# A change to a kernel

A Trainium2 kernel in Tile for eight cores. Each change is traced through the code before it is run; then its result is given, and at the end why.

## The inputs

From the reference program:

~~~python
kernel_name = 'mk_prb_d1_jaxref_r4_9bbe10'
~~~

The reference program's inputs, by name, type and shape, before any split over the cores:

~~~text
L0_attn_x: bfloat16 [2, 2048, 512]
L0_attn_Wq: bfloat16 [512, 512]
L0_attn_bq: bfloat16 [512]
L0_attn_Wk: bfloat16 [512, 64]
L0_attn_bk: bfloat16 [64]
L0_attn_Wv: bfloat16 [512, 64]
L0_attn_bv: bfloat16 [64]
L0_attn_Wo: bfloat16 [512, 512]
L0_attn_bo: bfloat16 [512]
L0_ffn_gate_w: bfloat16 [512, 8]
L0_ffn_w_gate: bfloat16 [8, 512, 352]
L0_ffn_w_up: bfloat16 [8, 512, 352]
L0_ffn_w_down: bfloat16 [8, 352, 512]
L0_ffn_sw_gate: bfloat16 [512, 704]
L0_ffn_sw_up: bfloat16 [512, 704]
L0_ffn_sw_down: bfloat16 [704, 512]
~~~

## The kernel

This version passes the check below. Parts that the changes do not touch are left out, as marked.

~~~python
import numpy as np
import ml_dtypes
import concourse.bass as bass
import concourse.tile as tile
from concourse import mybir
from concourse.libnrt import PhysicalAddress, get_dma_mask_from_physical, logical_to_physical_core_id
BF = mybir.dt.bfloat16
F32 = mybir.dt.float32
U32 = mybir.dt.uint32
ALU = mybir.AluOpType
ACTF = mybir.ActivationFunctionType
AX = mybir.AxisListType
GROUPS = [list(range(8))]
CAP = 96
NE = 8
D = 512
HT = [(0, 128), (128, 128), (256, 96)]
ST_T = [(0, 128), (128, 128), (256, 128), (384, 128), (512, 96), (608, 96)]
SHIFT = 60.0
SHIFT0 = 40.0
TORD = (3, 0, 1, 2)
NWARM = 26
# ... lines 23 to 28 stand in the diff
    bf = ml_dtypes.bfloat16
    ident = np.eye(128, dtype=np.float32)
    p = np.arange(128)
    ustrict = (p[:, None] < p[None, :]).astype(np.float32)
    ones = np.ones((128, 128), np.float32)
    tri = np.where(p[None, :] <= p[:, None], 0.0, NEG).astype(np.float32)
    bm = np.where((p[None, :] % 32) <= (p[:, None] % 32), NEG, 0.0).astype(np.float32)
    c = np.concatenate([ident, ustrict, ones, tri, bm], axis=1).astype(bf)
    a = np.zeros((4, 128, 128), np.float32)
    for j in range(4):
        for q in range(128):
            jj, ii = q // 32, q % 32
            r = ii if jj > j else ii - 1
            if r >= 0:
                a[j, r::32, q] = 1.0
    a = a.astype(bf)
# ... lines 45 to 58 stand in the diff
    with es:
        cp = es.enter_context(tc.sbuf_pool(name="consts", bufs=1))
        wk = es.enter_context(tc.sbuf_pool(name="work", bufs=2))
        dram = es.enter_context(tc.tile_pool(name="dram", bufs=1, space=bass.MemoryType.DRAM))
        one = es.enter_context(tc.sbuf_pool(name="one", bufs=1))
        ps = es.enter_context(tc.psum_pool(name="ps", bufs=2))
        psS = es.enter_context(tc.psum_pool(name="psS", bufs=5))
        psO = es.enter_context(tc.psum_pool(name="psO", bufs=1))
        def ct(shape, dt, name):
            return cp.tile(shape, dt, name=name)
        ordered = [False]
        def mmul(*a, **k):
            m = nc.tensor.matmul(*a, **k)
            if ordered[0]:
                tc.keep_in_program_order(m)
            return m
        def act(*a, **k):
            m = nc.scalar.activation(*a, **k)
            if ordered[0] and PINACT:
                tc.keep_in_program_order(m)
            return m
        def ptr(*a, **k):
            m = nc.tensor.transpose(*a, **k)
            if ordered[0]:
                tc.keep_in_program_order(m)
            return m
        pid_sp = nc.sync.partition_id()
        j_sp = nc.sync.snap(pid_sp % 4, min_val=0, max_val=3)
        warm = ct([128, 2], F32, "warm")
        nc.vector.memset(warm[:], 0.0)
        nc.scalar.activation(warm[:, 1:2], warm[:, 0:1], ACTF.Exp)
        pid_dve = nc.vector.partition_id()
        b4_dve = nc.vector.snap((pid_dve // 4) * 4, min_val=0, max_val=4)
        probe = ct([128, 16], F32, "probe")
        nc.vector.memset(probe[:], 0.0)
        nc.vector.tensor_copy(probe[:, 15:16], probe[:, bass.ds(b4_dve, 1)])
        xt = ct([128, 4, D], BF, "xt")
        xv = x[0].rearrange("(i j) d -> i j d", j=4)
        for t in TORD:
            nc.sync.dma_start(
                out=xt[:, t, :],
                in_=xv[128 * t : 128 * t + 128, bass.ds(j_sp, 1), :].rearrange("p o d -> p (o d)"),
# ... lines 101 to 103 left out
        ident, ustr, ones, tri, bmask = (cm[:, 128 * i : 128 * i + 128] for i in range(5))
# ... lines 105 to 112 left out
        wq = one.tile([128, 4, D], BF, name="wq", tag="wqQm")
        nc.sync.dma_start(out=wq[:], in_=ins["L0_attn_Wq"].rearrange("(k p) n -> p k n", p=128))
        gw = ct([128, 4, NE], BF, "gw")
        nc.sync.dma_start(out=gw[:], in_=ins["L0_ffn_gate_w"].rearrange("(k p) n -> p k n", p=128))
        base = ct([128, 16], F32, "base")
        nc.sync.dma_start(out=base[:], in_=base_d[:, :])
        amask = ct([128, 128], BF, "amask")
        lastl = nc.sync.dma_start(out=amask[:], in_=a_d[bass.ds(j_sp, 1), :, :].rearrange("o p n -> (o p) n"))
# ... lines 121 to 126 left out
        xn = ct([128, 4, D], BF, "xn")
        xnT = ct([128, 4, 512], BF, "xnT")
        xT = one.tile([128, 4, 512], BF, name="xT", tag="xTHs")
        pw = psO.tile([128, 512], F32, name="pw", tag="po")
        for i in range(NWARM):
            nc.tensor.matmul(pw[:, 128 * (i % 4) : 128 * (i % 4) + 128], ident, ident, start=True, stop=True)
        def transp1(s, dst, t, eng, keep=0):
            pt = ps.tile([128, 4, 128], BF, name="pt", tag="A")
            for k in range(4):
                nc.tensor.transpose(pt[:, k, :], s[:, t, 128 * k : 128 * k + 128], ident)
            for i in range(keep):
                tc.keep_in_program_order(
                    nc.tensor.matmul(pw[:, 128 * (i % 4) : 128 * (i % 4) + 128], ident, ident, start=True, stop=True))
            if eng is nc.scalar:
                nc.scalar.copy(dst[:, :, 128 * t : 128 * t + 128], pt[:])
            else:
                eng.tensor_copy(dst[:, :, 128 * t : 128 * t + 128], pt[:])
        pqf = {}
        def project_q(lo, n):
            nb_ = max(1, n // 128)
            qe = wk.tile([128, 4, n], BF, name=f"Qe{lo}", tag="P", bufs=3)
            if n == 128:
                pq = psS.tile([128, 4, 128], F32, name="pq", tag="S")
# ... lines 150 to 153 left out
                for g in range(4):
                    nc.scalar.activation(qe[:, g, :], pq[:, g, :], ACTF.Identity, bias=bq[:, g : g + 1])
            else:
                for g in range(4):
                    pq = psS.tile([128, n], F32, name="pq", tag="S")
# ... lines 159 to 161 left out
                    nc.scalar.activation(qe[:, g, :], pq[:], ACTF.Identity, bias=bq[:, g : g + 1])
            return qe
        Q4 = ct([128, 16, 512], BF, "Q4")
        Q4v = Q4[:].rearrange("p (g h) q -> p g h q", h=4)
        for t in TORD:
# ... lines 167 to 170 left out
            nc.vector.tensor_scalar(xn[:, t, :], xt[:, t, :], mv[:, t, 0:1], rstd[:, t : t + 1],
                                    ALU.subtract, ALU.mult)
            transp1(xn, xnT, t, nc.scalar, 4)
        kvown = ct([128, 512], BF, "kvown")
        pkv = psS.tile([128, 512], F32, name="pkv", tag="S")
        for k in range(4):
            nc.tensor.matmul(pkv[:], wkv[:, k, :], xnT[:, k, :], start=k == 0, stop=k == 3)
        nc.vector.tensor_scalar(kvown[:], pkv[:], bkv[:, 0:1], None, ALU.add)
        KVall = ct([128, 8, 512], BF, "KVall")
        coll = []
        with tc.collective(replica_groups=GROUPS, shared_outs=[KVall[:]], sems=1) as cc:
            (recv,) = cc.sems
            cc.remote_dma_broadcast_einops(KVall[:], kvown[:], remote_sem=recv, repeat="R p f -> S p R f")
            cc.wait_inc(recv, 16, acquire=[KVall[:]])
        Qe3 = project_q(384, 128)
        for hh in range(4):
            for r in range(4):
                if r == 3:
                    nc.scalar.copy(Q4v[32 * r : 32 * r + 32, :, hh, 384:512], Qe3[32 * hh : 32 * hh + 32, :, :])
                else:
                    nc.vector.tensor_copy(Q4v[32 * r : 32 * r + 32, :, hh, 384:512], Qe3[32 * hh : 32 * hh + 32, :, :])
        for t in range(4):
            transp1(xt, xT, t, nc.scalar)
        pcs = ps.tile([128, NE], F32, name="pcs", tag="A")
        for k in range(4):
            nc.tensor.matmul(pcs[:], ones, gw[:, k, :], start=k == 0, stop=k == 3)
        cs = ct([128, NE], F32, "cs")
        nc.scalar.copy(cs[:], pcs[:])
        plg = ps.tile([128, 4, NE], F32, name="plg", tag="A")
# ... lines 200 to 208 left out
        with tc.issue_after(lastw.ins):
            for hh in range(4):
                for r in range(4):
                    lastw2 = nc.sync.dma_start(out=Q4v[32 * r : 32 * r + 32, :, hh, 0:384],
                                               in_=Qe[32 * hh : 32 * hh + 32, :, :])
        swd = ct([128, 6, D], BF, "swd")
        wo = ct([128, 4, D], BF, "wo")
        bo = ct([128, D], BF, "bo")
        wg = ct([128, NE, 4, 352], BF, "wg")
        wu = ct([128, NE, 4, 352], BF, "wu")
        wd = ct([128, NE, 3, D], BF, "wd")
        with tc.issue_after(lastw2.ins):
            nc.sync.dma_start(out=swd[:, 0:4, :], in_=ins["L0_ffn_sw_down"][0:512, :].rearrange("(k p) n -> p k n", p=128))
            nc.sync.dma_start(out=swd[0:96, 4:6, :], in_=ins["L0_ffn_sw_down"][512:704, :].rearrange("(k p) n -> p k n", p=96))
            nc.sync.dma_start(out=bo[:], in_=ins["L0_attn_bo"].rearrange("(o n) -> o n", o=1).to_broadcast([128, D]))
            for e in range(NE):
                nc.sync.dma_start(out=wg[:, e, :, :], in_=ins["L0_ffn_w_gate"][e].rearrange("(k p) n -> p k n", p=128))
                nc.sync.dma_start(out=wu[:, e, :, :], in_=ins["L0_ffn_w_up"][e].rearrange("(k p) n -> p k n", p=128))
                nc.sync.dma_start(out=wd[:, e, 0:2, :], in_=ins["L0_ffn_w_down"][e, 0:256, :].rearrange("(k p) n -> p k n", p=128))
                nc.sync.dma_start(out=wd[0:96, e, 2, :], in_=ins["L0_ffn_w_down"][e, 256:352, :])
                if e == 0:
                    nc.sync.dma_start(out=wo[:], in_=ins["L0_attn_Wo"].rearrange("(k p) n -> p k n", p=128))
        KVb = one.tile([128, 16, 128], BF, name="KVb", tag="KVbOT")
        nc.vector.tensor_copy(
            KVb[:].rearrange("p kb (j i) -> p kb j i", j=4),
            KVall[:, bass.ds(b4_dve, 4), :].rearrange("p j (kb i) -> p kb j i", kb=16))
        KS = [ct([128, 4, 128], BF, f"KS{kv}") for kv in range(2)]
        KVr = KVb[:].rearrange("p (n r) k -> p n r k", r=4)
# ... lines 237 to 243 stand in the diff
        for b in range(2):
            for r in range(1, 4):
                nc.gpsimd.memset(Pd[b][:, r, :, 0 : 32 * r], 0.0)
        Xs = [dram.tile([NE * CAP, D], BF, name=f"Xs{h}") for h in range(2)]
        Ys = [dram.tile([NE * CAP, D], BF, name=f"Ys{h}") for h in range(2)]
        zero = one.tile([128, D], BF, name="zero", tag="sm")
        nc.vector.tensor_scalar(zero[:], KVb[:].rearrange("p a b -> p (a b)")[:, 0:512], 0.0, None, ALU.mult)
        for h in (1, 0):
            nc.gpsimd.dma_start(
# ... lines 253 to 265 stand in the diff
            posb = ct([128, 4, NE], F32, "posb")
            nc.vector.tensor_tensor(posb[:], pos[:], base[:, 0:8].unsqueeze(1).to_broadcast([128, 4, NE]), ALU.add)
            for kk in range(2):
                nc.vector.tensor_tensor(tmpo[:, kk, :, :], oh[:, kk, :, :], pos[:], ALU.mult)
            nc.vector.tensor_reduce(inw[:], tmpo[:], AX.X, ALU.add)
# ... lines 271 to 277 stand in the diff
            s0 = ct([128, 2, 4], F32, "s0")
            nc.vector.tensor_scalar(s0[:], inw[:], -100000.0, 100000.0, ALU.mult, ALU.add)
            nc.vector.tensor_tensor(s0[:], s0[:], slots[:], ALU.add)
            nc.vector.tensor_copy(sidx[:], s0[:])
            nc.vector.tensor_tensor(wts[:], wts[:], inw[:], ALU.mult)
            for h in (1, 0):
                scs = []
                for t in (2 * h + 1, 2 * h):
                    for kk in range(2):
                        sc = nc.gpsimd.indirect_dma_start(
                            out=Xs[h][:, :], out_offset=bass.IndirectOffsetOnAxis(ap=sidx[:, kk, t : t + 1], axis=0),
                            in_=xn[:, t, :], in_offset=None, bounds_check=NE * CAP - 1, oob_is_err=False)
                        for prev in scs:
                            tc.declare_no_dep(sc.ins, prev.ins, reason="distinct rows")
                        scs.append(sc)
        Qm = one.tile([128, 16, 128], BF, name="Qm", tag="wqQm")
        mneg = ct([128, 16], BF, "mneg")
        mT = ct([16, 128], BF, "mT")
        def first_tile_max():
            for g in range(4):
                kv = g // 2
                pm = ps.tile([128, 4, 128], F32, name="pm", tag="A")
                for hh in range(4):
                    mmul(pm[:, hh, :], Q4[32 * kv : 32 * kv + 32, 4 * g + hh, 0:128],
                                     kvown[32 * kv : 32 * kv + 32, 0:128], start=True, stop=True)
                sm = one.tile([128, 4, 128], F32, name="sm")
                nc.vector.tensor_tensor(sm[:], pm[:], tri.unsqueeze(1).to_broadcast([128, 4, 128]), ALU.add)
                nc.vector.tensor_reduce(mneg[:, 4 * g : 4 * g + 4], sm[:], AX.X, ALU.max, negate=True)
                yield 0.5
            pmt = ps.tile([16, 128], BF, name="pmt", tag="A")
            ptr(pmt[:], mneg[:], ident)
            nc.vector.tensor_copy(mT[:], pmt[:])
            for r in range(4):
                nc.gpsimd.dma_start(out=Qm[32 * r : 32 * r + 1, :, :], in_=mT[:])
            yield 0.2
        acc = ct([128, 4, D], F32, "acc")
        for t in range(4):
            nc.gpsimd.tensor_tensor(acc[:, t, :], xt[:, t, :], bo[:], ALU.add)
        def glu(dst, pg, n, hs):
            gu = wk.tile([128, 2, n], F32, name=f"gu{n}", tag="gu")
            nc.vector.tensor_copy(gu[:hs], pg)
            th = wk.tile([128, 256], F32, name="th")
            act(th[:hs, :n], gu[:hs, 0, :], ACTF.Tanh, scale=0.5)
            a = wk.tile([128, 256], F32, name="a")
            nc.vector.scalar_tensor_tensor(a[:hs, :n], th[:hs, :n], 1.0, gu[:hs, 0, :], ALU.add, ALU.mult)
            nc.vector.scalar_tensor_tensor(dst, a[:hs, :n], 0.5, gu[:hs, 1, :], ALU.mult, ALU.mult)
        Hs = one.tile([128, 6, 512], BF, name="Hs", tag="xTHs")
        def shared_stream():
            for i, (h0, hs) in enumerate(ST_T):
                for half in range(2):
                    pg = ps.tile([128, 2, 256], F32, name="pg", tag="A")
                    for gu, w in enumerate((swg, swu)):
                        for k in range(4):
                            mmul(pg[:hs, gu, :], w[:, k, h0 : h0 + hs], xnT[:, k, 256 * half : 256 * half + 256],
                                             start=k == 0, stop=k == 3)
                        if gu == 0:
                            yield 0.52
                    glu(Hs[:hs, i, 256 * half : 256 * half + 256], pg[:hs], 256, hs)
                    yield 0.53
            for t in range(4):
                pd = ps.tile([128, D], F32, name="pd", tag="A")
                for i, (h0, hs) in enumerate(ST_T):
                    mmul(pd[:], Hs[:hs, i, 128 * t : 128 * t + 128], swd[:hs, i, :], start=i == 0, stop=i == 5)
                    if i in (1, 3):
                        yield 0.53
                nc.vector.tensor_tensor(acc[:, t, :], acc[:, t, :], pd[:], ALU.add)
                yield 0.53
        def routed_stream(h):
            xgs, xgTs, Hes = {}, {}, {}
            def gather_in(p):
                xg = wk.tile([CAP, 2, D], BF, name="xg", tag="xg")
                nc.gpsimd.dma_start(out=xg[:], in_=Xs[h][2 * p * CAP : 2 * (p + 1) * CAP, :].rearrange("(a p) d -> p a d", p=CAP))
                xgs[p] = xg
            def turn(p):
                xg = xgs[p]
                pt = ps.tile([128, 2, 4, CAP], BF, name="ptx", tag="A")
                for a in range(2):
                    for k in range(4):
                        ptr(pt[:, a, k, :], xg[:, a, 128 * k : 128 * k + 128], ident[0:CAP, 0:CAP])
                xgT = wk.tile([128, 2, 4, CAP], BF, name="xgT")
                nc.vector.tensor_copy(xgT[:], pt[:])
                xgTs[2 * p], xgTs[2 * p + 1] = xgT[:, 0, :, :], xgT[:, 1, :, :]
            def up(e, tiles):
                if e not in Hes:
                    Hes[e] = wk.tile([128, 3, CAP], BF, name="He", bufs=3)
                i0, n = tiles[0], len(tiles)
                hs = HT[i0][1]
                pg = ps.tile([128, 2, n, CAP], F32, name="pgr", tag="A")
                for gu, w in enumerate((wg, wu)):
                    for i in tiles:
                        h0 = HT[i][0]
                        for k in range(4):
                            mmul(pg[:hs, gu, i - i0, :], w[:, e, k, h0 : h0 + hs], xgTs[e][:, k, :], start=k == 0, stop=k == 3)
                    if gu == 0 and n == 2:
                        yield 0.4
                glu(Hes[e][:hs, i0 : i0 + n, :].rearrange("p i q -> p (i q)"),
                    pg[:hs].rearrange("p g i q -> p g (i q)"), n * CAP, hs)
            def down(e):
                pd = ps.tile([CAP, D], F32, name="pdr", tag="A")
                for i, (h0, hs) in enumerate(HT):
                    mmul(pd[:], Hes[e][:hs, i, :], wd[:hs, e, i, :], start=i == 0, stop=i == 2)
                ye = wk.tile([CAP, D], BF, name="ye", tag="y")
                nc.vector.tensor_copy(ye[:], pd[:])
                nc.sync.dma_start(out=Ys[h][e * CAP : (e + 1) * CAP, :], in_=ye[:])
            gather_in(0)
            gather_in(1)
            turn(0)
            yield 0.45
            for e in range(NE):
                yield from up(e, (0, 1))
                yield 0.4
                if e % 2 == 0 and e + 2 < NE:
                    turn(e // 2 + 1)
                    if e + 4 < NE:
                        gather_in(e // 2 + 2)
                    yield 0.45
                yield from up(e, (2,))
                yield 0.4
                if e:
                    down(e - 1)
                    yield 0.8
# ... lines 399 to 416 stand in the diff
            tiles = [psS.tile([128, 512], F32, name="pS", tag="S") for _ in range(4)]
            def mm(o, l, rr, start, stop):
                mmul(o, l, rr, start=start, stop=stop, skip_group_check=diag)
            views = []
            for r in range(4):
                w = 128 - 32 * r if diag else 128
                views.append((tiles[r][:, 0 : 4 * w].rearrange("p (h q) -> p h q", h=4), w))
# ... lines 424 to 455 stand in the diff
                    mmul(po[:, hh, :], P[:, r, hh, :], Vs[:, 4 * n + r, kv, :],
# ... lines 457 to 466 stand in the diff
            while tails:
                t, g, ob = tails.pop(0)
# ... lines 469 to 486 stand in the diff
                    replica_groups=GROUPS, shared_outs=ev2, sems=2, alternate_barrier_sems=True)), ev2]
            cc = coll[0]
            ev = coll[1][t % 2]
            recv = cc.sems[t % 2]
            for arm in tc.SwitchCoreId([mybir.EngineType.Pool], n=256):
                rank = arm.logical % 8
                node = arm.node_id_4
                first = arm.logical - rank
# ... lines 495 to 501 stand in the diff
                        get_dma_mask_from_physical(logical_to_physical_core_id(first + r, node), dst_phys).bit_count()
                        for r in range(8))
                    cc.wait_inc(recv, total, acquire=[ev])
            views_out[t] = ev
        def emit_store(t):
            ev = views_out[t]
            for b in range(2):
                nc.sync.dma_start(
                    out=out[b].rearrange("(i j) d -> i j d", j=4)[128 * t : 128 * t + 128, :, :],
                    in_=ev[:, 4 * b : 4 * b + 4, :])
        def all_ffn():
            fm = first_tile_max()
            for i, c in enumerate(shared_stream()):
                yield c
                if 8 <= i <= 24 and i % 4 == 0:
                    yield next(fm)
            for h in (1, 0):
                yield from routed_stream(h)
                for tt in (2 * h + 1, 2 * h):
                    fetch(tt)
                    ready.append(tt)
        stack = es.enter_context(ExitStack())
        ready = []
        quads = [(t, g, n) for t in (3, 2, 1, 0) for g in range(4) for n in range(t + 1)]
        cost = [1.35 if n == t else 2.3 for t, g, n in quads]
        ffn = all_ffn()
        FTOT = 12 * 1.05 + 4 * 1.6 + 2.2 + 2 * (16 * 0.8 + 8 * 0.4 + 4 * 0.45)
        FEND = 0.96
        budget = 0.0
        done = 0.0
# ... lines 532 to 538 stand in the diff
            v2 = scores(*qq)
            Ps.append(pbuf(*qq))
            softexp(*qq, v2, Ps[-1], range(4))
        start_quad(quads[0])
        Vs = ct([128, 16, 2, 33], BF, "Vs")
        nc.gpsimd.memset(Vs[:, :, :, 32:33], 1.0)
        for hb in range(2):
            pv = psS.tile([128, 8, 128], BF, name="pv", tag="S")
            for k8 in range(8):
                nc.tensor.transpose(pv[:, k8, :], KVb[:, hb * 8 + k8, :], ident)
            nc.vector.tensor_copy(Vs[:, hb * 8 : hb * 8 + 8, :, 0:32],
                                  pv[:, :, 64:128].rearrange("p k (v d) -> p k v d", v=2))
        for _ in range(3):
            done += next(ffn)
        start_quad(quads[1])
        nmean = ct([128, 4], F32, "nmean")
        nmi = nc.vector.tensor_scalar(nmean[:], mv[:, :, 0], -1.0, None, ALU.mult)
        tc.keep_in_program_order(nmi)
        lg = ct([128, 4, NE], F32, "lg")
        top = ct([128, 4, 8], F32, "top")
        tix = ct([128, 4, 8], U32, "tix")
        pe_ = ct([128, 4, NE], F32, "pe_")
        nb = ct([128, 4], F32, "nb")
        ssum = ct([128, 4], F32, "ssum")
        for t in range(4):
            lgi = nc.vector.scalar_tensor_tensor(lg[:, t, :], cs[:], nmean[:, t : t + 1], plg[:, t, :], ALU.mult, ALU.add)
# ... lines 565 to 568 left out
        nc.vector.scalar_tensor_tensor(nb[:], top[:, :, 0], -1.0, rstd[:], ALU.mult, ALU.mult)
        for t in range(4):
            nc.scalar.activation(pe_[:, t, :], lg[:, t, :], ACTF.Exp, bias=nb[:, t : t + 1], scale=rstd[:, t : t + 1])
# ... lines 572 to 574 left out
        nc.vector.tensor_tensor(dl[:], dl[:], rstd[:], ALU.mult)
        nc.scalar.activation(p2[:], dl[:], ACTF.Exp)
        nc.vector.tensor_reduce(ssum[:], pe_[:], AX.X, ALU.add)
        wts = ct([128, 2, 4], F32, "wts")
        nc.vector.reciprocal(wts[:, 0, :], ssum[:])
        nc.vector.tensor_tensor(wts[:, 1, :], p2[:], wts[:, 0, :], ALU.mult)
        tif = ct([128, 2, 4], F32, "tif")
        nc.vector.tensor_copy(tif[:], tix[:, :, 0:2].rearrange("p t k -> p k t"))
        oh = ct([128, 2, 4, NE], F32, "oh")
        for kk in range(2):
            nc.vector.tensor_tensor(
                oh[:, kk, :, :], tif[:, kk, :].unsqueeze(2).to_broadcast([128, 4, NE]),
                base[:, 8:16].unsqueeze(1).to_broadcast([128, 4, NE]), ALU.is_equal)
        mm = ct([128, 4, NE], BF, "mm")
        mpre = ct([128, 4, NE], BF, "mpre")
        nc.vector.tensor_tensor(mm[:], oh[:, 0, :, :], oh[:, 1, :, :], ALU.add)
        for t in (0, 2):
            nc.vector.memset(mpre[:, t, :], 0.0)
            nc.vector.tensor_copy(mpre[:, t + 1, :], mm[:, t, :])
        gidx = ct([128, 2, 4], U32, "gidx")
# ... lines 595 to 600 stand in the diff
            while live and done < budget:
                c = next(ffn, None)
                if c is None:
                    live = False
                    break
                done += c
        for qi, (t, g, n) in enumerate(quads):
# ... lines 608 to 614 stand in the diff
                router_tail()
            if nxt:
                P2 = pbuf(*nxt)
                Ps.append(P2)
                softexp(*nxt, v2, P2, (0, 1))
            fill(0.5 * amount)
            if nxt:
                softexp(*nxt, v2, P2, (2, 3))
            fill(0.5 * amount)
            if qi == nq - 1:
                out_transpose()
# ... lines 626 to 650 stand in the diff
~~~

## The check

Each version is built for the chip and then run in the instruction-level simulator with its race detector on. The run must end, and the outputs must be finite and agree with the reference within bounds. A version can fail by a data race, a semaphore race, a deadlock, NaN or inf, wrong values, a read of memory that it has not written, or a refusal by the build. The simulator fills memory that was never written with NaN and refuses most reads of bytes that still belong to an earlier tile. Tile gives a tile its slot at its first write; tiles of one tag take their slots in the order in which the code first writes them, while other ready work may be reordered; a deadlock over slots is found when the kernel is built.

## Change 1, to the kernel above

~~~diff
--- before.py
+++ after.py
@@ -23,6 +23,7 @@
 PINACT = False
 SCALE = float(1.0 / np.sqrt(32.0))
 NEG = -1e30
+FORCE = 0
 def input_shard_spec():
     return {"L0_attn_x": ("core_a", None, None)}
 def _consts():
@@ -45,14 +46,18 @@
     base = np.zeros((128, 16), np.float32)
     base[:, :8] = CAP * np.arange(8)[None, :]
     base[:, 8:] = np.arange(8)[None, :]
-    return c, a, base
+    pos = 128 * (np.arange(4)[None, None, :, None]) + 4 * (p % 32)[None, None, None, :] + (p // 32)[None, None, None, :]
+    dm = np.where(pos <= 4 * p[None, :, None, None] + np.arange(4)[:, None, None, None], 0.0, NEG)
+    dm = dm.reshape(4, 128, 512).astype(bf)
+    return c, a, base, dm
 def kernel(tc, ins, outs):
     nc = tc.nc
     out = outs[0]
     x = ins["L0_attn_x"]
-    c_np, a_np, base_np = _consts()
+    c_np, a_np, base_np, dm_np = _consts()
     c_d = nc.inline_tensor(c_np, name="c_main")
     a_d = nc.inline_tensor(a_np, name="c_amask")
+    dm_d = nc.inline_tensor(dm_np, name="c_dmask")
     base_d = nc.inline_tensor(base_np, name="c_base")
     from contextlib import ExitStack
     es = ExitStack()
@@ -237,7 +242,8 @@
         for kv in range(2):
             for r in range(4):
                 nc.vector.tensor_copy(KS[kv][32 * r : 32 * r + 32, :, :], KVr[32 * kv : 32 * kv + 32, :, r, :])
-        nbias = ct([128, 2], F32, "nbias")
+        nbias = ct([128, 3], F32, "nbias")
+        nc.gpsimd.memset(nbias[:, 2:3], 0.0)
         nc.gpsimd.memset(nbias[:, 0:1], -SHIFT)
         nc.gpsimd.memset(nbias[:, 1:2], -SHIFT0)
         Pd = [ct([128, 4, 4, 128], BF, f"Pd{b}") for b in range(2)]
@@ -253,13 +259,17 @@
                 out=Xs[h][:, :].rearrange("(a p) d -> p a d", p=128),
                 in_=zero[:].unsqueeze(1).to_broadcast([128, NE * CAP // 128, D]),
             )
+        slots = ct([128, 2, 4], F32, "slots")
+        posv = ct([128, 2, 4], F32, "posv")
+        wfull = ct([128, 2, 4], F32, "wfull")
+        inws = ct([128, 2], BF, "inws")
+        rcall = ct([128, 4, 4, 4], F32, "rcall")
         def router_tail():
             ppos = ps.tile([128, 4 * NE], F32, name="ppos", tag="A")
             mmul(ppos[:], ustr, mm[:].rearrange("p t e -> p (t e)"), start=True, stop=False)
             mmul(ppos[:], ones, mpre[:].rearrange("p t e -> p (t e)"), start=False, stop=True)
             pos = ct([128, 4, NE], F32, "pos")
             nc.vector.tensor_copy(pos[:], ppos[:].rearrange("p (t e) -> p t e", e=NE))
-            slots = ct([128, 2, 4], F32, "slots")
             inw = ct([128, 2, 4], F32, "inw")
             tmpo = ct([128, 2, 4, NE], F32, "tmpo")
             sidx = ct([128, 2, 4], U32, "sidx")
@@ -271,7 +281,12 @@
             for kk in range(2):
                 nc.vector.tensor_tensor(tmpo[:, kk, :, :], oh[:, kk, :, :], posb[:], ALU.mult)
             nc.vector.tensor_reduce(slots[:], tmpo[:], AX.X, ALU.add)
+            nc.vector.tensor_copy(posv[:], inw[:])
+            nc.vector.tensor_copy(wfull[:], wts[:])
             nc.vector.tensor_scalar(inw[:], inw[:], float(CAP), None, ALU.is_lt)
+            with nc.allow_low_precision("counts up to 4"):
+                for h in range(2):
+                    nc.vector.tensor_reduce(inws[:, h : h + 1], inw[:, :, 2 * h : 2 * h + 2], AX.XY, ALU.add)
             g0 = ct([128, 2, 4], F32, "g0")
             nc.vector.tensor_tensor(g0[:], slots[:], inw[:], ALU.mult)
             nc.vector.tensor_copy(gidx[:], g0[:])
@@ -399,18 +414,20 @@
             down(NE - 1)
             yield 0.8
         ygs = {}
-        def fetch(t):
+        def fetch(t, idx=None):
+            idx = gidx if idx is None else idx
             ygs[t] = wk.tile([128, 2, D], BF, name="yg2", tag="yg")
             for kk in range(2):
                 nc.gpsimd.indirect_dma_start(
                     out=ygs[t][:, kk, :], out_offset=None, in_=Ys[t // 2][:, :],
-                    in_offset=bass.IndirectOffsetOnAxis(ap=gidx[:, kk, t : t + 1], axis=0))
-        def combine(t, kk):
-            nc.vector.scalar_tensor_tensor(acc[:, t, :], ygs[t][:, kk, :], wts[:, kk, t : t + 1], acc[:, t, :], ALU.mult, ALU.add)
+                    in_offset=bass.IndirectOffsetOnAxis(ap=idx[:, kk, t : t + 1], axis=0))
+        def combine(t, kk, w=None):
+            w = wts if w is None else w
+            nc.vector.scalar_tensor_tensor(acc[:, t, :], ygs[t][:, kk, :], w[:, kk, t : t + 1], acc[:, t, :], ALU.mult, ALU.add)
         OTa = one.tile([128, 4, 4, 128], BF, name="OTa", tag="KVbOT")
         OT = [OTa[:, t, :, :] for t in range(4)]
         dcount = [0]
-        def scores(t, g, n):
+        def scores(t, g, n, mrow=None):
             kv = g // 2
             q0 = 128 * t
             diag = n == t
@@ -424,32 +441,32 @@
             for r in (3, 2, 1, 0):
                 v, w = views[r]
                 pr = slice(32 * r, 32 * r + 32)
-                mm(v, KS[kv][pr, n, :], Q4[pr, 4 * g : 4 * g + 4, q0 + 128 - w : q0 + 128], True, not diag)
+                mm(v, KS[kv][pr, n, :], Q4[pr, 4 * g : 4 * g + 4, q0 + 128 - w : q0 + 128], True, not diag and mrow is None)
             if diag:
                 for r in (3, 2, 1, 0):
                     v, w = views[r]
                     pr = slice(32 * r, 32 * r + 32)
-                    mm(v[:, :, 0:32], amask[pr, :], bmask[pr, :].rearrange("p (h q) -> p h q", h=4), False, t != 0)
-            if t == 0:
+                    mm(v[:, :, 0:32], amask[pr, :], bmask[pr, :].rearrange("p (h q) -> p h q", h=4), False, mrow is None)
+            if mrow is not None:
                 for r in (3, 2, 1, 0):
                     v, w = views[r]
-                    mm(v, ones[32 * r : 32 * r + 1, :], Qm[32 * r : 32 * r + 1, 4 * g : 4 * g + 4, 128 - w : 128], False, True)
+                    mm(v, ones[32 * r : 32 * r + 1, :], mrow[32 * r : 32 * r + 1, 4 * g : 4 * g + 4, 128 - w : 128], False, True)
             return views
         def pbuf(t, g, n):
             if n == t:
                 dcount[0] += 1
                 return Pd[dcount[0] % 2]
             return wk.tile([128, 4, 4, 128], BF, name="P", tag="P", bufs=3)
-        def softexp(t, g, n, views, P, rs):
+        def softexp(t, g, n, views, P, rs, bias=None):
             for r in rs:
                 v, w = views[r]
                 act(P[:, r, :, 128 - w : 128], v, ACTF.Exp,
-                                     bias=nbias[:, 1:2] if t == 0 else nbias[:, 0:1], scale=SCALE)
+                    bias=bias if bias is not None else nbias[:, 1:2] if t == 0 else nbias[:, 0:1], scale=SCALE)
         pos_ = {}
-        def values(t, g, n, P):
+        def values(t, g, n, P, own=None):
             kv = g // 2
             if n == 0:
-                pos_[0] = psO.tile([128, 4, 33], F32, name="po", tag="po")
+                pos_[0] = psO.tile([128, 4, 33], F32, name="po", tag="po") if own is None else own
             po = pos_[0]
             for r in range(4):
                 for hh in range(4):
@@ -457,10 +474,10 @@
                                      start=n == 0 and r == 0 and hh == 0, stop=n == t and r == 3 and hh == 3,
                                      skip_group_check=True)
             if n == t:
-                rc = wk.tile([128, 4], F32, name="rc")
-                nc.vector.reciprocal(rc[:], po[:, :, 32])
+                rc = rcall[:, t, g, :]
+                nc.vector.reciprocal(rc, po[:, :, 32])
                 ob = wk.tile([128, 4, 32], BF, name="ob")
-                nc.vector.tensor_tensor(ob[:], po[:, :, 0:32], rc[:].unsqueeze(2).to_broadcast([128, 4, 32]), ALU.mult)
+                nc.vector.tensor_tensor(ob[:], po[:, :, 0:32], rc.unsqueeze(2).to_broadcast([128, 4, 32]), ALU.mult)
                 tails.append((t, g, ob))
         tails = []
         def out_transpose():
@@ -469,18 +486,106 @@
                 pot = ps.tile([128, 128], BF, name="pot", tag="A")
                 ptr(pot[:], ob[:].rearrange("p h d -> p (h d)"), ident)
                 nc.vector.tensor_copy(OT[t][:, g, :], pot[:])
-        views_out = {}
-        def emit_final(t):
+        fins = {}
+        def make_fin(t):
             pp = ps.tile([128, D], F32, name="pp", tag="A")
             for g in range(4):
                 mmul(pp[:], OT[t][:, g, :], wo[:, g, :], start=g == 0, stop=g == 3)
-            fin = wk.tile([128, D], BF, name="fin")
-            nc.vector.tensor_tensor(fin[:], acc[:, t, :], pp[:], ALU.add)
+            if t not in fins:
+                fins[t] = wk.tile([128, D], BF, name="fin")
+            nc.vector.tensor_tensor(fins[t][:], acc[:, t, :], pp[:], ALU.add)
+        def exact_attention(h):
+            QmX = Hs[:].rearrange("p a b -> p (a b)")[:, 0:2048].rearrange("p (h q) -> p h q", h=16)
+            dm = one.tile([128, 4, 128], BF, name="dm", tag="sm")
+            nc.sync.dma_start(out=dm[:], in_=dm_d[bass.ds(j_sp, 1), :, :].rearrange("o p (r k) -> (o p) r k", r=4))
+            for t in (2 * h + 1, 2 * h):
+                rm = wk.tile([128, 16, 16], F32, name="rm", tag="gu")
+                for g in range(4):
+                    kv = g // 2
+                    for n in range(t + 1):
+                        for r in range(4):
+                            pr = slice(32 * r, 32 * r + 32)
+                            px = psS.tile([128, 4, 128], F32, name="px", tag="S")
+                            for hh in range(4):
+                                mmul(px[:, hh, :], Q4[pr, 4 * g + hh, 128 * t : 128 * t + 128], KS[kv][pr, n, :],
+                                     start=True, stop=True)
+                            if n == t:
+                                nc.vector.tensor_tensor(px[:], px[:], dm[:, r, :].unsqueeze(1).to_broadcast([128, 4, 128]), ALU.add)
+                            nc.vector.tensor_reduce(rm[:, 4 * n + r, 4 * g : 4 * g + 4], px[:], AX.X, ALU.max)
+                mx = wk.tile([128, 16], BF, name="mx")
+                nc.vector.tensor_reduce(mx[:], rm[:, 0 : 4 * t + 4, :].rearrange("p k h -> p h k"), AX.X, ALU.max, negate=True)
+                pmx = ps.tile([16, 128], BF, name="pmx", tag="A")
+                ptr(pmx[:], mx[:], ident)
+                mTx = wk.tile([16, 128], BF, name="mTx")
+                nc.vector.tensor_copy(mTx[:], pmx[:])
+                for r in range(4):
+                    nc.gpsimd.dma_start(out=QmX[32 * r : 32 * r + 1, :, :], in_=mTx[:])
+                for g in range(4):
+                    own = ps.tile([128, 4, 33], F32, name="pox", tag="A")
+                    for n in range(t + 1):
+                        v2 = scores(t, g, n, QmX)
+                        P = pbuf(t, g, n)
+                        softexp(t, g, n, v2, P, range(4), nbias[:, 2:3])
+                        values(t, g, n, P, own)
+                    out_transpose()
+        def overflow_experts(h):
+            for p in (1, 2):
+                iw = wk.tile([128, 2, 4], F32, name="iw")
+                up_ = wk.tile([128, 2, 4], F32, name="up_")
+                nc.vector.tensor_scalar(up_[:], posv[:], float(CAP * (p + 1)), None, ALU.is_lt)
+                nc.vector.scalar_tensor_tensor(iw[:], posv[:], float(CAP * p), up_[:], ALU.is_ge, ALU.mult)
+                sl = wk.tile([128, 2, 4], F32, name="sl")
+                nc.vector.tensor_scalar(sl[:], slots[:], float(-CAP * p), None, ALU.add)
+                gx = wk.tile([128, 2, 4], F32, name="gx")
+                nc.vector.tensor_tensor(gx[:], sl[:], iw[:], ALU.mult)
+                gi = wk.tile([128, 2, 4], U32, name="gi")
+                nc.vector.tensor_copy(gi[:], gx[:])
+                nc.vector.tensor_scalar(up_[:], iw[:], -100000.0, 100000.0, ALU.mult, ALU.add)
+                nc.vector.tensor_tensor(up_[:], up_[:], sl[:], ALU.add)
+                si = wk.tile([128, 2, 4], U32, name="si")
+                nc.vector.tensor_copy(si[:], up_[:])
+                nc.vector.tensor_tensor(iw[:], iw[:], wfull[:], ALU.mult)
+                for t in (2 * h + 1, 2 * h):
+                    for kk in range(2):
+                        nc.gpsimd.indirect_dma_start(
+                            out=Xs[h][:, :], out_offset=bass.IndirectOffsetOnAxis(ap=si[:, kk, t : t + 1], axis=0),
+                            in_=xn[:, t, :], in_offset=None, bounds_check=NE * CAP - 1, oob_is_err=False)
+                for _ in routed_stream(h):
+                    pass
+                for t in (2 * h + 1, 2 * h):
+                    fetch(t, gi)
+                    for kk in range(2):
+                        combine(t, kk, iw)
+        def verify(h):
+            nonlocal_ordered = ordered[0]
+            okb = wk.tile([128, 32], F32, name="okb")
+            rcv = rcall[:, 2 * h : 2 * h + 2, :, :].rearrange("p t g h -> p (t g h)")
+            nc.vector.tensor_scalar(okb[:], rcv, 1e-30, None, ALU.is_ge)
+            okc = wk.tile([128, 32], F32, name="okc")
+            nc.vector.scalar_tensor_tensor(okc[:], rcv, 1e30, okb[:], ALU.is_le, ALU.mult)
+            okv = wk.tile([128, 1], BF, name="okv")
+            with nc.allow_low_precision("counts up to 32"):
+                nc.vector.tensor_reduce(okv[:], okc[:], AX.X, ALU.add)
+            pf = ps.tile([1, 1], F32, name="pf", tag="A")
+            mmul(pf[:], okv[:], ones[:, 0:1], start=True, stop=False)
+            mmul(pf[:], inws[:, h : h + 1], ones[:, 0:1], start=False, stop=True)
+            fl = ct([1, 1], U32, f"fl{h}")
+            nc.vector.tensor_copy(fl[:], pf[:])
+            ordered[0] = False
+            cnt = nc.values_load(fl[0:1, 0:1], min_val=0, max_val=128 * 36, skip_runtime_bounds_check_because="a sum of 128 counts up to 36")
+            with tc.If(cnt != 128 * 36 + FORCE, preferred_fallthrough_block=False):
+                exact_attention(h)
+                overflow_experts(h)
+                for t in (2 * h + 1, 2 * h):
+                    if t in fins:
+                        make_fin(t)
+            ordered[0] = nonlocal_ordered
+        views_out = {}
+        def send(t):
             if t in (3, 1):
                 if t == 3:
                     ev2 = [KVall[:], sgu[:].rearrange("p g k n -> p (g k n)")[:, 0:4096].rearrange("p (r d) -> p r d", r=8)]
                 else:
-                    stack.close()
                     ev2 = [wtile[:].rearrange("p e k n -> p (e k n)")[:, 0:4096].rearrange("p (r d) -> p r d", r=8)
                            for wtile in (wg, wu)]
                 coll[:] = [stack.enter_context(tc.collective(
@@ -495,7 +600,7 @@
                 dst_phys = logical_to_physical_core_id(first, node)
                 dst = PhysicalAddress.from_phys(dst_phys, node_id=node)
                 cc.remote_dma(
-                    ev[:, rank, :], fin[:], remote_sem=recv, pid=dst.pnc, routing_id=dst.rid,
+                    ev[:, rank, :], fins[t][:], remote_sem=recv, pid=dst.pnc, routing_id=dst.rid,
                     dma_engine_mask=get_dma_mask_from_physical(arm.pa.phys, dst_phys))
                 if rank == 0:
                     total = sum(
@@ -532,7 +637,6 @@
         live = True
         prev = None
         ended = None
-        sent = {}
         ordered[0] = True
         Ps = []
         def start_quad(qq):
@@ -595,6 +699,7 @@
         nq = len(quads)
         since = None
         stored = []
+        checked = None
         def fill(amount):
             nonlocal live, done, budget
             budget += amount
@@ -608,7 +713,7 @@
             amount = cost[qi] / (FEND * sum(cost)) * FTOT
             nxt = quads[qi + 2] if qi + 2 < nq else None
             if nxt:
-                v2 = scores(*nxt)
+                v2 = scores(*nxt, Qm if nxt[0] == 0 else None)
             out_transpose()
             values(t, g, n, Ps.pop(0))
             if qi == 0:
@@ -626,25 +731,33 @@
             if since is None and 2 in ready:
                 since = qi
             if since is not None:
-                plan = {3: ("c", 3, 0), 4: ("c", 3, 1), 5: ("c", 2, 0), 6: ("c", 2, 1)}
-                todo = plan.get(qi - since)
-                if todo:
-                    combine(todo[1], todo[2])
-                for tt, after in ((3, 5), (2, 7)):
-                    if tt not in sent and t < tt and qi >= since + after and len(sent) == 3 - tt:
-                        emit_final(tt)
-                        sent[tt] = qi
-                        break
-                for tt in list(sent):
-                    if sent[tt] == qi - 2:
-                        emit_store(tt)
-                        stored.append(tt)
+                if qi == since + 3:
+                    combine(3, 0)
+                    combine(3, 1)
+                if qi == since + 4:
+                    combine(2, 0)
+                    combine(2, 1)
+                if not checked and t < 2 and qi >= since + 5 and not tails:
+                    verify(1)
+                    checked = qi
+                if checked:
+                    for tt in (3, 2):
+                        if qi == checked + 4 - tt:
+                            make_fin(tt)
+                            send(tt)
+                            if tt == 2:
+                                stack.close()
+                        if qi == checked + 6 - tt:
+                            emit_store(tt)
+                            stored.append(tt)
         fill(1000.0)
-        for t in (3, 2, 1, 0):
-            if t not in sent:
-                for kk in range(2):
-                    combine(t, kk)
-                emit_final(t)
-            if t not in stored:
-                emit_store(t)
+        assert checked and len(stored) == 2
+        for t in (1, 0):
+            for kk in range(2):
+                combine(t, kk)
+            make_fin(t)
+        verify(0)
+        for t in (1, 0):
+            send(t)
+            emit_store(t)
         stack.close()
~~~

### Trace

1. The diff, in order.
 - `FORCE = 0`; `_consts` gains `dm` [4,128,512], inlined as `dm_d`.
 - `nbias` grows to 3 columns; column 2 is memset 0.
 - `slots` moves out of `router_tail`; new `posv`, `wfull`, `inws`, `rcall`.
 - `router_tail` fills `posv`, `wfull`, `inws`.
 - `fetch`, `combine`, `scores`, `softexp`, `values` gain optional arguments; `values` may set `pos_[0]` to `own`.
 - `rc` becomes a slice of `rcall`.
 - New `make_fin`, `exact_attention`, `overflow_experts`, `verify`, `send`; the first four use, among others, tags A, S, P, gu, xg, xgT, He, y, yg, sm.
 - `stack.close()` moves after `send(2)`.
 - `plan` becomes conditions on `since` and `checked`; the tail uses `verify(0)`.

2. Constants. `pos` is [1,1,4,32] after broadcast and `dm` is [4,128,4,32]-like: the axes are core j, partition, r... The index arrays are `arange(4)[None,None,:,None]` against `p` on the last axis (128), so `dm` is [4,128,4,128], reshaped to [4,128,512]. The count agrees with the `r=4` rearrange in `exact_attention`.

3. First writers. `posv` copies `inw` before `inw` is overwritten by `is_lt`, so it holds positions. `wfull` copies `wts` before `wts` is multiplied by `inw`. `inws` [128,2] is a bf16 reduction under `allow_low_precision`. Each is written in `router_tail`, before any `verify`. `nbias[:, 2:3]` is memset. These close.

4. Flag arithmetic. Per half `rcv` is 2*4*4 = 32 values, so `okv` is 32 when all are good, and `inws[:, h]` sums 2*2 = 4. The matmul sums over 128 partitions: 128*36. The PSUM pair uses `start=True`, then `start=False`, one group. With `FORCE = 0`, all values of `rcv` good and no overflow the If is skipped at run time. The body is still traced and scheduled, so its slots and its Python state count.

5. When is `verify(1)` called? The condition is `t < 2 and qi >= since + 5 and not tails`. `values` appends to `tails` when `n == t`, and the pop comes only at the next iteration's `out_transpose()`. At t = 0 every quad has n = t, so `tails` is never empty there except on the last quad. At t = 1, n = 1 also leaves it full. Thus the call falls on a quad (1, g, 0).

6. Which one? Costs: t=3 gives 4*8.25 = 33, t=2 gives 4*5.95 = 23.8, t=1 14.6, t=0 5.4, total 76.8. FTOT = 12.6+6.4+2.2+35.6 = 56.8, so the budget is about 0.77 per unit of cost. The FFN finishes `routed_stream(1)` at 21.2+17.8 = 39, near cost 50.6, around qi 24 or 25. Five later, with t=1 and n=0, is qi 30, quad (1,1,0). The `since + 5` minimum and `assert checked` are therefore met. At qi 30 the budget is about 48.3, so `routed_stream(0)` is about 9.3 into its 17.8: near expert 4. It is suspended at a `yield`, not finished.

7. Question: is the state of the interrupted quad kept? At (1,1,0), `values` set `pos_[0]` to a psO tile and wrote with `start` on its first matmul. Then `verify(1)` traces `exact_attention(1)`, whose `values(t, g, n, P, own)` at n = 0 executes `pos_[0] = psO.tile(...) if own is None else own`, so `pos_[0]` becomes the `pox` tile. The last is from t=2, g=3. Nothing restores it. The next iteration is `values(1,1,1)`: n is 1, so `po = pos_[0]` is that `pox`, with `start` false throughout. At best half the sum is lost: the psO partial is never read, and with the If skipped `pox` has no matmul of its own. This is a fault on every schedule.

8. What does it do to slots? `pox` is in `ps`, tag A, `bufs=2`. A release depends on all accessors, and its last accessors are now the matmuls, `reciprocal` and `tensor_tensor` of `values(1,1,1)`, outside and after the If. So one of two A slots stays taken through the whole of `overflow_experts(1)`, which follows `exact_attention` in the same If. Instructions outside an If cannot be interleaved with those inside.

9. Other tags held by the suspended `routed_stream(0)`. `xgT` has the pool's 2 buffers. Near expert 4 the tile of experts 4,5 is still to be read by later `up` calls, and after `turn(3)` a second one is live too. So at most one `xgT` slot is free inside the If. `He` has 3: `Hes[3]` awaits `down(3)` and `Hes[4]` may be partly filled, leaving one or two.

10. Inner `routed_stream(1)` with one free A slot and at most one free `xgT`. `turn(0)`: `ptx` takes the A slot, the copy takes the `xgT` slot (if none is free, it stops here). Expert 0's first `up` runs through the single A slot. Then `turn(1)`: `ptx` takes the A slot and its copy needs another `xgT`. The inner first `xgT` still feeds `up(0, (2,))` and expert 1. Those `up` calls need an A slot for `pgr`; one is held by `pox` (freed after the If), the other by `ptx` (freed by the copy that waits for `xgT`). The outer `xgT` is freed after the If too. The wait closes on itself. If the generator happens to stand in `up`'s middle yield, the outer `pgr` holds the second A slot and the body meets the wall earlier.

11. Could the `gather_in` calls or `P` matter first? Inner xg tiles can rotate through one slot, since `turn(0)` frees it. P: the pending quads are (1,1,1), in a `Pd`, and (1,2,0), one of 3 P slots, so P rotates. A pending `Pd` would be overwritten by `exact_attention`, but only in a taken branch. S tiles are consumed by `softexp` before `verify`. These add no earlier fault.

12. Legality of new operands: `tensor_tensor` into `px` writes fp32 PSUM from VectorE with one PSUM tensor input, which the Trainium skill's PSUM page allows; `dm` is in SBUF. GpSimd touches only SBUF and DRAM. `sm`, `gu`, `yg` tags are free by then: `first_tile_max` ends during the shared stream and combines 3 and 2 come at since+3 and +4. Moving `stack.close()` after `send(2)` follows both sends.

13. Weighing. Two faults rest on printed lines: the overwritten `pos_[0]`, certain, which would give wrong or foreign data in quad (1,1,1) if it ran; and the exhaustion of A with `xgT` inside the If, which depends on where the FFN generator stands, but every position near expert 4 leads to it. A slot cycle is found while building, before any values are compared. The forecast is a deadlock at the build, with a foreign-tile read or wrong values next.

Verdict before the run: it deadlocks (chance of passing: 7 in 100).

### Result

The version deadlocked.

~~~text
concourse.bass_interp.DeadlockException: Deadlock detected!
Tile P_3041 (needed by I-2614, BassTileConditionalBlock from kernel.py::576) is waiting for a slot of tag 'P' (without tag= or offset=, a tile's tag is its name) of pool 'work' (bufs=3); only 1 of that tag's slots is held (by P_2548), but this control-flow block can't start until as many are free as its body uses.
If the tiles on a line above must be live at the same time, raise bufs= for their tag or give some of them another tag.
Core 0, ins I-5313, InstMatmult from kernel.py::76 deadlocked waiting for instruction I-4312, InstMatmult from kernel.py::76 to start in instruction I-5313
Core 0, ins I-5314, InstMatmult from kernel.py::76 deadlocked waiting for instruction I-5313, InstMatmult from kernel.py::76 to start in instruction I-5314
Core 0, ins I-5318, InstMatmult from kernel.py::76 deadlocked waiting for instruction I-5314, InstMatmult from concourse/kernels/
~~~

## Trying a fix

The conditional block I-2614 needs every 'P' slot its body uses: `exact_attention(1)` makes more than three off-diagonal P tiles, so all of `bufs=3`. P_2548 holds one. `verify(1)` falls on a quad (1, g, 0); `Ps` then holds (1, g, 1) in a `Pd` and (1, g+1, 0) in a P tile, already written by `softexp`, whose `values` comes after the If. Block and reader wait for each other, started by `if not checked and t < 2`. The suspended `routed_stream(0)` holds xgT and He likewise, `pox` stays live through `pos_[0]`, and a taken arm would overwrite the pending `Pd`. The repair here drains both pipelines before the If. Extra slots would not restore `pos_[0]` or `Pd`, and PSUM's eight banks are taken, so `verify(1)` goes after `fill(1000.0)` and the last combines.

~~~diff
--- before.py
+++ after.py
@@ -699,6 +699,4 @@
         nq = len(quads)
         since = None
-        stored = []
-        checked = None
         def fill(amount):
             nonlocal live, done, budget
@@ -738,22 +736,16 @@
                     combine(2, 0)
                     combine(2, 1)
-                if not checked and t < 2 and qi >= since + 5 and not tails:
-                    verify(1)
-                    checked = qi
-                if checked:
-                    for tt in (3, 2):
-                        if qi == checked + 4 - tt:
-                            make_fin(tt)
-                            send(tt)
-                            if tt == 2:
-                                stack.close()
-                        if qi == checked + 6 - tt:
-                            emit_store(tt)
-                            stored.append(tt)
         fill(1000.0)
-        assert checked and len(stored) == 2
+        assert since is not None and since + 4 < nq and not tails and not Ps
         for t in (1, 0):
             for kk in range(2):
                 combine(t, kk)
+        verify(1)
+        for t in (3, 2):
+            make_fin(t)
+            send(t)
+            emit_store(t)
+        stack.close()
+        for t in (1, 0):
             make_fin(t)
         verify(0)
~~~

After `fill(1000.0)` the FFN generator has ended, `Ps` and `tails` are empty, and the combines have released both yg tiles, so no slot that the body needs for a new tile is held across either If. Only `fins[1]` and `fins[0]` live across the second, and its body makes no fin tile. The first collective closes before the second If and before `wg` and `wu` become receive buffers. A second fault inside the body, hidden by the first deadlock, is the main remaining risk. Chance of passing: 70 in 100.

The patched version passed the check.

The run confirms that with no P tile pending at either If the build completes and the values agree; no chip ran it. An If whose count equals `128 * 36` is skipped at run time, and nothing printed shows that either body ran, so the agreement says nothing of the values that the bodies compute. Whether the FFN's tiles would have blocked too was not tested alone. The patch cures the fault, and gives up checking and sending tiles 3 and 2 while attention and FFN still run. `values` still overwrites `pos_[0]`, harmless here because no quad follows; a `verify(1)` between two quads of one (t, g) would need it restored.

## Why change 1 failed

A Tile If is scheduled as one unit, and the message gives the rule: it starts only when each tag has as many free slots as its body uses for the tiles that it first writes. A tile written before the If and read after it, by work that cannot be reordered ahead of the block, keeps its slot until the block has run. In the kernel before the change `pbuf` had no If round it, so slots came back one at a time.

On a chip. The build stops while the instructions are being ordered, so no program exists and nothing reaches a chip.

The trace in hindsight. The deadlock came by tag `P`, while steps 8 to 10 and 13 blame A with `xgT`. The mechanism of steps 8 and 9, a slot whose last readers come after the If against a body that cannot be interleaved, is the right kind.

Step 11 is false: "one of 3 P slots, so P rotates". The body uses three, two are free, and the block must have all three before it starts. This step had the real holder, (1,2,0), in hand, so its close, "These add no earlier fault", is false too. Its claim that inner `xg` tiles "can rotate through one slot" rests on the same mistake: the body uses both `xg` slots, so the block needs both free.

Step 10 is false in the same way: it lets the body start and run out of slots part of the way through, but the block never started, so no tile inside it waited. Step 13's "every position near expert 4 leads to it" rests on that walk and is not shown by the runs.

Step 7's `pos_[0]` overwrite follows from the printed lines. The patched version keeps the line and passes because both calls of `verify` now come after the last quad.

Step 2 opens with a wrong shape: `p` has 128 entries, so `pos` is [1,1,4,128], not [1,1,4,32]. The step ends with the right `dm`, and nothing turns on it.

To carry over. When a Tile If is added in a software-pipelined loop, count for each tag the slots that its body uses plus those held by other tiles written before it and read after it. The block starts only when all that it needs are free, so rotation inside the body does not help.
